# A change to a kernel

A Trainium2 kernel in Tile. Each change is traced through the code before it is run; then its result is given, and at the end why.

## The inputs

From the reference program:

~~~python
kernel_name = 'mk_conv_attn_hybrid_d2_conv_nchw128_f0ea8f'
~~~

The reference program's inputs, by name, type and shape:

~~~text
x: float32 [4, 128, 64, 64]
L0_conv_w_off: float32 [18, 128, 3, 3]
L0_conv_b_off: float32 [18]
L0_conv_w_mask: float32 [9, 128, 3, 3]
L0_conv_b_mask: float32 [9]
L0_conv_weight: float32 [128, 128, 3, 3]
L0_conv_bias: float32 [128]
L1_attn_rx_theta: float32 [8]
L1_attn_ry_theta: float32 [8]
L1_attn_w_comb: float32 [128, 128]
L1_attn_b_comb: float32 [128]
L1_attn_w1: float32 [512, 8]
L1_attn_b1: float32 [512]
L1_attn_w2: float32 [128, 512]
L1_attn_b2: float32 [128]
L1_attn_g1: float32 [128]
L1_attn_beta1: float32 [128]
L1_attn_g2: float32 [128]
L1_attn_beta2: float32 [128]
L1_ffn_router_w: float32 [128, 8]
L1_ffn_router_b: float32 [8]
L1_ffn_expert_w: float32 [8, 128, 128]
L1_ffn_expert_b: float32 [8, 128]
~~~

## The kernel

This version passes the check below. Parts that the changes do not touch are left out, as marked.

~~~python
import math
from contextlib import ExitStack
import concourse.bass as bass
import concourse.tile as tile
from concourse import mybir
from concourse.masks import make_identity
from concourse._compat import with_exitstack
F32 = mybir.dt.float32
I32 = mybir.dt.int32
F32R = mybir.dt.float32r
AF = mybir.ActivationFunctionType
ALU = mybir.AluOpType
AX = mybir.AxisListType
PE = mybir.EngineType.PE
DVE = mybir.EngineType.DVE
SP = mybir.EngineType.SP
POOL = mybir.EngineType.Pool
PSUM = bass.MemoryType.PSUM
DRAM = bass.MemoryType.DRAM
P = 128
C = 128
HH = 64
WW = 64
NPOS = HH * WW
NBLK = NPOS // P
CH = 512
NCH = NPOS // CH
KK = 9
HEADS = 16
HD = 8
NGRP = 4
FFN = 512
NE = 8
TW = WW + 3
LO = -2.0
HI = HH + 0.5
ROUND = 12582912.0
LAG = 2
LOTS = ([range(8)], [range(8)], [range(4), range(4, 8)], [[c] for c in range(8)])
NKT = 8
NP2 = 7
NV = 3
NF2 = 12
QW = 12
QG = 4 * QW
QR = HEADS * QW + 24
PI2_A = 6.28125
PI2_B = 2.0 * math.pi - PI2_A
SIN = (-0.1666666596354223, 0.00833324210801853, -0.00019822735835019672, 2.6347445557912756e-06)
class Beside:
    STEP = 1.82
    RATE = 0.44
    LATE = 0.50
    def __init__(self):
        self.now = self.credit = self.dve = self.pool = self.bank = 0.0
        self.lock = None
        self.rate = self.RATE
        self.queue = []
        self.deferred = []
    def later(self, when, emit):
        self.deferred.append((when, emit))
    def flush(self, until=None):
        while self.deferred:
            due = min(self.deferred, key=lambda d: d[0])
            if until is not None and due[0] > until:
                return
            self.deferred.remove(due)
            due[1]()
    def add(self, name, gen, rank, first=False):
        job = dict(name=name, gen=gen, rank=rank, late=not first, ready=self.now, need=None)
        if self._next(job):
            self.queue.append(job)
            self._sort()
    def _sort(self):
        self.queue.sort(key=lambda j: (j["rank"], j["late"]))
    def _next(self, job):
        job["need"] = next(job["gen"], None)
        return job["need"] is not None
    def _run(self, job):
        pe, dve, lat, hold, _ = job["need"]
        end = self.now
        if pe:
            end = self.now + 0.45 + pe
            self.credit -= pe
        if dve:
            self.dve = max(self.dve, end + (0.2 if pe else 0.0)) + dve
            end = self.dve
        if pe and hold is not None:
            self.bank = end
            self.lock = job if hold else None
        job["ready"] = end + lat if lat >= 0.0 and (pe or lat) else self.now
        self.floor = 0.0
        if not self._next(job):
            self.queue.remove(job)
        job["ready"] = max(job["ready"], self.floor)
    def _fits(self, job, backlog):
        pe, dve, lat, hold, after = job["need"]
        if max(job["ready"], after) > self.now + 0.3:
            return False
        if (dve or not pe) and self.dve - self.now > backlog:
            return False
        return not pe or hold is None or not (
            self.lock not in (None, job) or (self.lock is None and self.bank > self.now + 0.4)
        )
    def step(self, backlog):
        self.now += self.STEP
        self.flush(self.now)
        self.credit = min(self.credit + self.rate, self.RATE)
# ... lines 109 to 117 left out
    def rank(self, name, rank):
        for j in self.queue:
            if j["name"] == name:
                j["rank"] = rank
        self._sort()
    def has(self, name):
        return any(j["name"] == name for j in self.queue)
    def force(self, name):
        def begin(job):
            pe, dve, lat, hold, after = job["need"]
            return max(self.now, job["ready"], after, self.dve - 2.0, self.bank if pe else 0.0)
# ... lines 129 to 134 left out
        self.now = begin(job)
# ... lines 136 to 138 left out
    def gathered(self):
        self.pool = max(self.pool, self.now + 0.3) + 3.9
        return self.pool + 2.8
    def powered(self):
        self.pool = max(self.pool, self.dve + 0.2) + 1.1
        self.floor = self.pool + 0.3
    def drain(self, name=None):
        while True:
            self.flush()
            left = [j for j in self.queue if name is None or j["name"] == name]
            if not left:
                return
            job = left[0] if left[0]["need"][3] is None else self.lock or left[0]
            self._run(job)
FREE = -1.0
def need(pe=0.0, dve=0.0, lat=0.0, hold=False, after=0.0):
    return pe, dve, lat, hold, after
def ve(n, ops=1):
    return ops * (0.17 + n / 960.0)
MM256 = 0.44
MM128 = 0.23
def tr(n):
    return 0.13 + 0.115 * n
@with_exitstack
# ... lines 163 to 184 left out
):
    nc = tc.nc
    NB = x.shape[0]
    xf = x.rearrange("b c h w -> b c (h w)")
    of = out.rearrange("b c h w -> b c (h w)")
    cpool = ctx.enter_context(tc.tile_pool(name="const", bufs=1))
    big = ctx.enter_context(tc.tile_pool(name="big", bufs=1))
    work = ctx.enter_context(tc.tile_pool(name="work", bufs=2))
    dram = ctx.enter_context(tc.tile_pool(name="table", bufs=1, space=DRAM))
    ps_s = ctx.enter_context(tc.tile_pool(name="ps_s", bufs=3, space=PSUM))
    ps_a = ctx.enter_context(tc.tile_pool(name="ps_a", bufs=1, space=PSUM))
    ps_m = ctx.enter_context(tc.tile_pool(name="ps_m", bufs=1, space=PSUM))
    beside = Beside()
    prepared = {}
    progress = {}
    featuring = []
    alone = []
    def misc(name):
        if alone:
            return ps_s.tile([P, 2, 512], F32, tag="sc", name=name)[:, 0, :]
        return ps_m.tile([P, 512], F32, tag="misc", name=name)
    def by_columns(dst, lhsT, rhs, start, stop):
        for c in range(0, P, 32):
            nc.tensor.matmul(
                dst[c : c + 32], lhsT=lhsT[:, c : c + 32], rhs=rhs, start=start, stop=stop
            )
    ident = cpool.tile([P, P], F32, name="ident")
    make_identity(nc, ident)
    expo = cpool.tile([P, 4], F32, name="expo")
    nc.vector.memset(expo, -0.5)
    def load(ap, shape, name):
        t = cpool.tile(shape, F32, name=name)
        nc.scalar.dma_start(out=t, in_=ap)
        return t
    def load_bc(ap, n, name):
        t = cpool.tile([P, n], F32, name=name)
        nc.scalar.dma_start(out=t, in_=ap.to_broadcast([P, n]))
        return t
    gm = load(gmean, [P, P], "gm")
    NTAB = 2
    tabs = [dram.tile([TW * TW, 4 * C], F32, name=f"tab{i}") for i in range(NTAB)]
    zero = work.tile([P, 4, 4, P], F32, tag="et", name="zero", bufs=2)
    zero = zero.rearrange("p r h x -> p r (h x)")[:TW, :2]
    nc.gpsimd.memset(zero, 0.0)
    def borders(tab, queue):
        tv = tab.rearrange("(y x) c -> y x c", x=TW)
        for s in (0, TW - 2):
            queue.dma_start(out=tv[s : s + 2].rearrange("y x c -> x y c"), in_=zero)
            queue.dma_start(out=tv[2 : TW - 2, s : s + 2, :], in_=zero[: TW - 4])
    borders(tabs[0], nc.scalar)
    wom_sb = cpool.tile([P, KK, 32], F32, name="wom_sb")
    nc.vector.memset(wom_sb, 0.0)
    nc.scalar.dma_start(out=wom_sb[:, :, :27], in_=wom)
    bom_sb = cpool.tile([P, 1], F32, name="bom_sb")
# ... lines 239 to 249 left out
    vec_sb = cpool.tile([P, 6, C], F32, name="vec_sb")
# ... lines 251 to 253 left out
    rw_sb = cpool.tile([P, 32], F32, name="rw_sb")
# ... lines 255 to 259 left out
    w1_4 = work.tile([32, FFN], F32, tag="f2", name="w1_4", bufs=NF2)
    for i in range(4):
        nc.scalar.dma_start(out=w1_4[HD * i : HD * (i + 1), :], in_=w1)
    is_lo = cpool.tile([32, 1], F32, name="is_lo")
    is_hi = cpool.tile([32, 1], F32, name="is_hi")
    pick = ident[:32, :32].rearrange("p (r l d) -> p l r d", l=2, d=HD)
    w1_h = work.tile([32, FFN], F32R, tag="f2", name="w1_h", bufs=NF2)
    w1_x = cpool.tile([32, FFN], F32R, name="w1_x")
    down = cpool.tile([P, NE], F32, name="down")
    for e in range(NE):
        nc.vector.memset(down[:, e : e + 1], float(NE - e))
    def cosine(dst, a, n, r, cost):
        nc.vector.tensor_scalar(n, a, 1.0 / (2.0 * math.pi), ROUND, ALU.mult, ALU.add)
        nc.vector.tensor_scalar(n, n, ROUND, None, ALU.subtract)
        yield need(dve=2 * cost)
        for part in (PI2_A, PI2_B):
            nc.vector.scalar_tensor_tensor(a, n, -part, a, ALU.mult, ALU.add)
        yield need(dve=3 * cost)
        nc.vector.tensor_scalar(n, a, -1.0, -math.pi / 2.0, ALU.mult, ALU.add)
        nc.vector.scalar_tensor_tensor(a, a, -math.pi / 2.0, n, ALU.add, ALU.max)
        yield need(dve=2 * cost)
        nc.vector.tensor_tensor(n, a, a, ALU.mult)
        nc.vector.tensor_scalar(r, n, -SIN[-1], None, ALU.mult)
        yield need(dve=(len(SIN) - 1) * cost)
        for c in SIN[-2::-1]:
            nc.vector.scalar_tensor_tensor(r, r, -c, n, ALU.add, ALU.mult)
        yield need(dve=cost)
        nc.vector.scalar_tensor_tensor(dst, r, -1.0, a, ALU.add, ALU.mult)
    def rsqrt(dst, var, eps, n, tag):
        t = work.tile([P, n], F32, tag=tag, name=tag)
        nc.vector.tensor_scalar(t, var, eps, None, ALU.add)
        beside.later(
            beside.dve, lambda: nc.gpsimd.tensor_tensor(dst, t, expo[:, :n], ALU.pow)
        )
        beside.powered()
    cry = cpool.tile([P, HD], F32, name="cry")
    cry_n = cpool.tile([P, HD], F32, name="cry_n")
    cry_r = cpool.tile([P, HD], F32, name="cry_r")
    def settle():
        nc.vector.tensor_reduce(is_hi, pick[:, 0], AX.XY, ALU.add)
        nc.vector.tensor_reduce(is_lo, pick[:, 1], AX.XY, ALU.add)
        nc.vector.tensor_copy(w1_h, w1_4)
        nc.vector.tensor_tensor(w1_4, w1_4, w1_h.bitcast(F32), ALU.subtract)
        nc.vector.tensor_scalar(w1_h, w1_h.bitcast(F32), is_hi, None, ALU.mult)
        nc.vector.scalar_tensor_tensor(w1_x, w1_4, is_lo, w1_h.bitcast(F32), ALU.mult, ALU.add)
        for _ in cosine(cry, ry_sb, cry_n, cry_r, 0.0):
            pass
    NFX = 1
    fxs = []
    for i in range(NFX):
        t = big.tile([P, 4, QR], F32, name=f"fx{i}")
# ... lines 311 to 314 left out
    def parked(shape, name, n=2):
        return [
            [dram.tile(shape, F32, name=f"{name}{i}_{c}") for c in range(NCH)] for i in range(n)
        ]
# ... lines 319 to 325 left out
    smd = [dram.tile([32, KK, 4, 4, P], F32, name=f"smd{i}") for i in range(2)]
    etd = [
        [[dram.tile([P, 4, 4 * P], F32, name=f"etd{g}_{i}_{kt}") for kt in range(4)] for i in range(2)]
        for g in range(NGRP)
    ]
    def group_norm(b, xc, got):
        st = work.tile([P, 8, 6], F32, tag="gn_st", name=f"gn_st{b}")
        for i in range(8):
            yield need(dve=ve(512))
            nc.vector.bn_stats(st[:, i, :], xc[:, 512 * i : 512 * (i + 1)])
        yield need(dve=0.3, lat=0.3)
        mv = work.tile([P, 2], F32, tag="gn_mv", name=f"gn_mv{b}")
        nc.vector.bn_aggr(mv, st)
        yield need(pe=0.31, dve=0.4, lat=0.3)
        pm = misc(f"gn_pm{b}")
        nc.tensor.matmul(pm[:, 0:1], lhsT=gm, rhs=mv[:, 0:1], start=True, stop=True)
        mg = work.tile([P, 1], F32, tag="gn_mg", name=f"gn_mg{b}")
        nc.vector.tensor_copy(mg, pm[:, 0:1])
        d = work.tile([P, 1], F32, tag="gn_d", name=f"gn_d{b}")
        nc.vector.tensor_tensor(d, mv[:, 0:1], mg, ALU.subtract)
        nc.vector.scalar_tensor_tensor(d, d, d, mv[:, 1:2], ALU.mult, ALU.add)
        yield need(pe=0.31, dve=0.2, lat=0.2)
        pv = misc(f"gn_pv{b}")
        nc.tensor.matmul(pv[:, 0:1], lhsT=gm, rhs=d, start=True, stop=True)
        rs = work.tile([P, 1], F32, tag="gn_rs", name=f"gn_rs{b}")
        rsqrt(rs, pv[:, 0:1], 1e-5, 1, "gn_t")
        got.extend((mg, rs))
    def corner_table(b, xc, mg, rs, tab):
        tv = tab.rearrange("(y x) (k c) -> y x k c", x=TW, c=C)
        for ch in range(NBLK // 8):
# ... lines 356 to 358 left out
            tok = work.tile([P, 3, 4 * C], F32, tag="v", name=f"tok{b}_{ch}", bufs=NV)
            tok = tok.rearrange("p k (q c) -> p (k q) c", c=C)[:, :8]
            for i in range(0, 8, 4):
# ... lines 362 to 370 left out
                )
            def put(ch=ch, tok=tok):
                for par in range(2):
                    for k in range(4):
                        y0 = 16 * ch + par + 2 - k // 2
                        x0 = 2 - k % 2
                        queue = nc.scalar if b == 0 and k % 2 else nc.sync
                        queue.dma_start(
                            out=tv[y0 : y0 + 15 : 2, x0 : x0 + WW, k].rearrange("y x c -> x y c"),
                            in_=tok[WW * par : WW * (par + 1)],
                        )
            beside.later(beside.dve, put)
    def offsets(b, xn, idx, wt):
        xn3 = xn.rearrange("p (h w) -> p h w", w=WW)
        HB = NBLK // 2
        for half in range(2):
            blk = slice(HB * half, HB * (half + 1))
            def temp(name, n):
                return work.tile([P, HB, n], F32, tag="p2", name=f"{name}{b}_{half}", bufs=NP2)
# ... lines 390 to 407 left out
            oc = work.tile([P, 512], F32, tag="p2", name=f"oc{b}_{half}", bufs=NP2)
# ... lines 409 to 435 left out
            def of_axis(t, a):
                return t.rearrange("p j (k a) -> p j k a", a=2)[:, :, :, a]
            nc.vector.tensor_scalar(mk, mk, 1.0, None, ALU.add)
            nc.vector.reciprocal(mk, mk)
            nc.vector.tensor_scalar(
                ix, of_axis(fl, 0), float(TW), 2.0 * TW + 2.0, ALU.mult, ALU.add
            )
            nc.vector.tensor_tensor(idx[:, blk, :], ix, of_axis(fl, 1), ALU.add)
# ... lines 444 to 452 left out
    def deform(b, tab, idx, wt):
        AHEAD = NV - 1
        units = [
            (ch, kg, j) for ch in range(NCH) for kg in range(3) for j in range(4 * ch, 4 * ch + 4)
        ]
        def gather(_, kg, j):
            v = work.tile([P, 3, 4 * C], F32, tag="v", name=f"v{b}_{j}_{kg}", bufs=NV)
            for k in range(3):
                kk = 3 * kg + k
                nc.gpsimd.indirect_dma_start(
                    out=v[:, k, :], out_offset=None, in_=tab,
                    in_offset=bass.IndirectOffsetOnAxis(ap=idx[:, j, kk : kk + 1], axis=0),
                )
            return v, beside.gathered()
        sent = 0.0
        ahead = [gather(*units[n]) for n in range(AHEAD)]
        for n, (ch, kg, j) in enumerate(units):
            progress[b] = 0.1 + 0.9 * n / len(units)
            v, landed = ahead.pop(0)
            v4 = v.rearrange("p k (q c) -> p (k q) c", c=C)
            w12 = wt[:, j, 3 * kg : 3 * kg + 3, :].rearrange("p k q -> p (k q)")
            yield need(dve=ve(1536), after=landed)
            nc.vector.tensor_tensor(v4, v4, w12[:, :, None].to_broadcast([P, 12, C]), ALU.mult)
            yield need(dve=ve(768) + ve(384))
            nc.vector.tensor_tensor(v[:, :, : 2 * C], v[:, :, : 2 * C], v[:, :, 2 * C :], ALU.add)
            nc.vector.tensor_tensor(v[:, :, :C], v[:, :, :C], v[:, :, C : 2 * C], ALU.add)
            yield need(dve=ve(384))
            if j % 4 == 0:
                beside.flush(sent)
                tr9 = work.tile([P, 3, 4, 4, 32], F32, tag="tr", name=f"tr{b}_{ch}_{kg}", bufs=1)
            for k in range(3):
                nc.vector.transpose(
                    out=tr9[:, k, :, j % 4, :],
                    in_=v[:, k, :C].rearrange("p (c i) -> p c i", i=32),
                )
            if n + AHEAD < len(units):
                beside.later(beside.dve, lambda u=units[n + AHEAD]: ahead.append(gather(*u)))
            if j % 4 < 3:
                continue
            while kg == 0 and len(featuring) > 1:
                yield need(lat=1.0)
            def put(ch=ch, kg=kg, tr9=tr9):
                for o in range(4):
                    nc.sync.dma_start(
                        out=smd[ch % 2][:, 3 * kg : 3 * kg + 3, :, o].rearrange(
                            "i k c n -> i (k c) n"
                        ),
                        in_=tr9[32 * o : 32 * (o + 1)].rearrange("p k c j t -> p (k c) (j t)"),
                    )
            sent = beside.dve
            beside.later(sent, put)
            if kg == 2:
                while featuring:
                    yield need(lat=1.0)
                featuring.append(True)
                beside.later(
                    beside.dve + 0.1,
                    lambda ch=ch: beside.add("prepare", convolved(b, ch), 0.5, True),
                )
        while featuring:
            yield need(lat=1.0)
    def convolved(b, ch):
        xr = work.tile([P, CH], F32, tag="p2", name=f"xr{b}_{ch}", bufs=NP2)
        nc.sync.dma_start(out=xr, in_=xf[b, :, CH * ch : CH * (ch + 1)])
        yield need(lat=2.5)
        sT = big.tile([P, KK, CH], F32, tag="xs", name=f"sT{b}_{ch}")
        def get(kg):
            for c in range(4):
                nc.sync.dma_start(
                    out=sT[32 * c : 32 * (c + 1), 3 * kg : 3 * kg + 3],
                    in_=smd[ch % 2][:, 3 * kg : 3 * kg + 3, c].rearrange("i k o n -> i k (o n)"),
                )
        get(0)
        yield need(lat=6.0)
        for k in range(KK):
            if k in (1, 4):
                get((k + 2) // 3)
            for hf in range(2):
                last = k == KK - 1 and hf == 1
                yield need(pe=MM256, dve=ve(128, 4) if last else 0.0, lat=0.2 if last else FREE, hold=not last)
                if k == 0 and hf == 0:
                    po = misc(f"conv_ps{b}_{ch}")
                by_columns(
                    po[:, 256 * hf : 256 * (hf + 1)], wconv_sb[:, k, :],
                    sT[:, k, 256 * hf : 256 * (hf + 1)], k == 0 and hf == 0, last,
                )
        for o in range(4):
# ... lines 540 to 543 left out
            )
        yield need(pe=tr(4), dve=ve(512))
        pt = misc(f"x2_ps{b}_{ch}")
        for k in range(4):
            nc.tensor.transpose(pt[:, P * k : P * (k + 1)], xr[:, P * k : P * (k + 1)], ident)
        x2 = work.tile([P, 4, C], F32, tag="p2", name=f"x2_{b}_{ch}", bufs=NP2)
        nc.vector.tensor_copy(x2, pt.rearrange("p (i c) -> p i c", c=C))
        beside.later(beside.dve, lambda: nc.sync.dma_start(out=x2d[b][ch], in_=x2))
        mean = work.tile([P, 4], F32, tag="lt_m", name=f"mean{b}_{ch}")
        rstd = work.tile([P, 4], F32, tag="lt_r", name=f"rstd{b}_{ch}")
        yield from features(b, ch, x2, mean, rstd)
    def layer_norm_stats(src, mean, rstd, tag):
        mv = work.tile([P, 4, 2], F32, tag=f"{tag}_mv", name=f"{tag}_mv")
        for i in range(4):
            if i % 2 == 0:
                yield need(dve=2 * (ve(128) + 0.15))
            st = work.tile([P, 6], F32, tag=f"{tag}_st", name=f"{tag}_st", bufs=4)
            nc.vector.bn_stats(st, src[:, i, :])
            nc.vector.bn_aggr(mv[:, i, :], st)
        yield need(dve=0.2, lat=0.2)
        nc.vector.tensor_copy(mean, mv[:, :, 0])
        rsqrt(rstd, mv[:, :, 1], 1e-5, 4, f"{tag}_t")
    def normalized(dst, src, mean, rstd):
        for i in range(4):
            nc.vector.tensor_scalar(
                dst[:, i, :], src[:, i, :], mean[:, i : i + 1], rstd[:, i : i + 1],
                ALU.subtract, ALU.mult,
            )
    def features(b, ch, x2, mean, rstd):
        yield from layer_norm_stats(x2, mean, rstd, "lt")
        def temp(name, shape=(P, 4 * C), dt=F32):
            return work.tile(list(shape), dt, tag="p2", name=f"{name}{b}_{ch}", bufs=NP2)
        fx, f4 = fxs[ch % NFX]
        xt, a, n, r = temp("xt"), temp("ra"), temp("rn"), temp("rr")
        yield need(dve=ve(128, 4))
        normalized(xt.rearrange("p (i c) -> p i c", c=C), x2, mean, rstd)
        beside.later(
            beside.dve,
            lambda: nc.sync.dma_start(out=xtd[b][ch].rearrange("p i c -> p (i c)"), in_=xt),
        )
        yield need(dve=ve(512, 2))
# ... lines 585 to 590 left out
        yield need(dve=ve(64, 7))
# ... lines 592 to 594 left out
        yield need(dve=ve(64, 7), lat=0.2)
        nc.vector.tensor_tensor(q8[:, :, :, 1], c8[:, :, :, 0], c8[:, :, :, 1], ALU.mult)
        for d in range(2, HD):
            nc.vector.tensor_tensor(q8[:, :, :, d], q8[:, :, :, d - 1], c8[:, :, :, d], ALU.mult)
        beside.later(beside.dve, lambda: nc.gpsimd.tensor_copy(f4[:, :, :, :HD], q8))
        def put_values():
            for g in range(NGRP):
                nc.sync.dma_start(out=fqd[b % 2][ch][g], in_=fx[:, :, QG * g : QG * (g + 1) + 24])
        beside.later(beside.dve + 2.0, put_values)
        yield need(pe=tr(4), dve=ve(512, 2))
        pt = misc(f"fT_ps{b}_{ch}")
        for i in range(4):
# ... lines 607 to 609 left out
        nc.vector.tensor_tensor(lo.bitcast(F32R), pt, hi, ALU.subtract)
        def put(part, fT):
            kd = kTd[b % 2][ch].rearrange("(h l r d) n -> l r h d n", l=2, r=2, d=HD)
            qd = qTd[b % 2][ch].rearrange("(h r l d) n -> l r h d n", l=2, r=2, d=HD)
            for rep in range(2):
                nc.sync.dma_start(out=kd[part, rep], in_=fT)
                nc.sync.dma_start(out=qd[part, rep], in_=fT)
        beside.later(beside.dve - ve(512), lambda: put(0, hi))
        beside.later(beside.dve, lambda: put(1, lo))
        prepared[b, ch] = beside.dve + 7.0
        featuring.clear()
    def prepare(b):
        xs = big.tile([P, KK, CH], F32, tag="xs", name=f"xc{b}")
        xc = xs.rearrange("p k n -> p (k n)")[:, :NPOS]
        for i in range(4):
            nc.sync.dma_start(
                out=xc[:, 1024 * i : 1024 * (i + 1)], in_=xf[b, :, 1024 * i : 1024 * (i + 1)]
            )
        tab = tabs[b % NTAB]
        yield need(lat=8.0)
        got = []
        yield from group_norm(b, xc, got)
        yield from corner_table(b, xc, *got, tab)
        idx = work.tile([P, NBLK, KK], I32, tag="idx", name=f"idx{b}", bufs=1)
        wt = work.tile([P, NBLK, KK, 4], F32, tag="wt", name=f"wt{b}", bufs=1)
        yield from offsets(b, xc, idx, wt)
        if b == 0:
            settle()
            borders(tabs[1], nc.sync)
        yield from deform(b, tab, idx, wt)
    def bc4(v):
        return v[:, None, :].to_broadcast([P, 4, C])
    def temp2(name, shape=(P, 4, C)):
        return work.tile(list(shape), F32, tag="f2", name=name, bufs=NF2)
    def transposed(src, tag, got):
        yield need(pe=tr(4), dve=ve(512), lat=0.2)
        pt = misc(f"{tag}_ps")
        for i in range(4):
            nc.tensor.transpose(pt[:, P * i : P * (i + 1)], src[:, i, :], ident)
        t = temp2(f"{tag}T", (P, 512))
        nc.vector.tensor_copy(t, pt)
        got.append(t)
    def attention_out(b, ch, r, aT, a4):
        yield need(dve=ve(512))
        nc.vector.tensor_tensor(r, r, bc4(b_comb), ALU.add)
        yield need(dve=ve(512), lat=0.2)
# ... lines 656 to 665 left out
        m = work.tile([P, 4], F32, tag="ln_m", name=f"m1{b}_{ch}")
        rs = work.tile([P, 4], F32, tag="ln_r", name=f"r1{b}_{ch}")
        yield from layer_norm_stats(r, m, rs, "ln")
        yield need(dve=ve(128, 4))
        normalized(a4, r, m, rs)
        yield need(dve=ve(512, 2), lat=0.2)
        nc.vector.tensor_tensor(a4, a4, bc4(g1), ALU.mult)
        nc.vector.tensor_tensor(a4, a4, bc4(beta1), ALU.add)
    def feed_forward(b, ch, x4, a4):
        z3 = [
            work.tile([P, 4, HD], F32, tag=f"zf{k}", name=f"zf{k}{b}_{ch}") for k in range(3)
        ]
        zf = z3[0]
        yield need(dve=3 * ve(32))
        nc.vector.tensor_copy(zf, a4[:, :, :HD])
        yield from cosine(zf, *z3, ve(32))
        zx = work.tile([P, 4, 4, HD], F32, tag="zx", name=f"zx{b}_{ch}")
        yield need(dve=ve(32, 4), lat=0.2)
# ... lines 684 to 686 left out
        nc.vector.tensor_copy(zx[:, :, 1::2, :], zx[:, :, 0::2, :])
        yield need(pe=tr(4), dve=ve(512), lat=0.2)
        pz = misc(f"z_ps{b}_{ch}")
        for i in range(4):
# ... lines 691 to 693 left out
        zT = work.tile([32, 512], F32R, tag="f2", name=f"zT{b}_{ch}", bufs=NF2)
# ... lines 695 to 703 left out
        yield need(dve=ve(512))
# ... lines 705 to 717 left out
        m = work.tile([P, 4], F32, tag="ln_m", name=f"m2{b}_{ch}")
        rs = work.tile([P, 4], F32, tag="ln_r", name=f"r2{b}_{ch}")
        yield from layer_norm_stats(a4, m, rs, "ln")
        yield need(dve=ve(128, 4))
        normalized(a4, a4, m, rs)
        yield need(dve=ve(512, 2))
        nc.vector.tensor_tensor(a4, a4, bc4(g2), ALU.mult)
        nc.vector.tensor_tensor(a4, a4, bc4(beta2), ALU.add)
        yield need(dve=ve(512))
        nc.vector.tensor_tensor(x4, x4, a4, ALU.add)
    def experts(b, ch, x4):
        m = work.tile([P, 4], F32, tag="ln_m", name=f"m3{b}_{ch}")
        rs = work.tile([P, 4], F32, tag="ln_r", name=f"r3{b}_{ch}")
        yield from layer_norm_stats(x4, m, rs, "ln")
        yield need(dve=ve(128, 4), lat=0.2)
# ... lines 733 to 737 left out
        def small(name, n=NE):
            return work.tile([P, 4, n] if n > 1 else [P, 4], F32, tag=name, name=f"{name}{b}_{ch}")
        def bcx(t):
            return t[:, :, None].to_broadcast([P, 4, NE])
# ... lines 742 to 744 left out
        yield need(pe=MM128, dve=ve(128), lat=0.2)
# ... lines 746 to 751 left out
        lT = work.tile([P, P], F32, tag="lT", name=f"lT{b}_{ch}")
        nc.vector.tensor_copy(lT, pl[:, :P])
        yield need(pe=tr(1), dve=ve(32, 3), lat=2.0)
# ... lines 755 to 776 left out
        yield need(dve=ve(32, 3), lat=0.2)
# ... lines 778 to 780 left out
        yield need(pe=tr(4), dve=ve(512), lat=0.2)
# ... lines 782 to 796 left out
        for i in range(4):
            ws = [temp2(f"eo{b}_{ch}_{i}_{hf}") for hf in range(2)]
            for hf in range(2):
                for part in range(2):
                    yield need(pe=MM256, dve=ve(512) if part else 0.0, lat=FREE, hold=not part)
                    if part == 0:
                        pe = misc(f"e_ps{b}_{ch}_{i}_{hf}")
                    e0 = 4 * hf + 2 * part
                    by_columns(
                        pe[:, 256 * part : 256 * (part + 1)], uT[:, P * i : P * (i + 1)],
                        ew_sb[:, e0 : e0 + 2, :].rearrange("p e c -> p (e c)"), True, True,
                    )
# ... lines 809 to 820 left out
        yield from transposed(x4, f"y{b}_{ch}", got)
        y = got.pop()
        beside.later(
            beside.dve,
            lambda: nc.sync.dma_start(out=of[b, :, CH * ch : CH * (ch + 1)], in_=y),
        )
    def finish(b, ch):
        x4 = temp2(f"x4_{b}_{ch}")
        nc.sync.dma_start(out=x4, in_=x2d[b][ch])
        rows = atd[b][ch].rearrange("g (h d) n -> (g h) d n", d=32)
        aT = temp2(f"aT{b}_{ch}", (P, CH))
        nc.sync.dma_start(out=aT, in_=rows[:, :HD])
        rd = work.tile([P, CH // HD], F32, tag="rd", name=f"rd{b}_{ch}")
        nc.sync.dma_start(out=rd, in_=rows[:, HD].rearrange("h (q n) -> h q n", q=HD))
        r = temp2(f"r{b}_{ch}")
        nc.sync.dma_start(out=r, in_=xtd[b][ch])
        yield need(lat=4.0)
        yield need(dve=0.6, lat=0.1)
        nc.vector.reciprocal(rd, rd)
        yield need(lat=3.5)
        nc.sync.dma_start(out=rdd[b][ch].rearrange("h q n -> (h q) n"), in_=rd)
        yield need(lat=6.0)
        a4 = temp2(f"a4_{b}_{ch}")
        nc.sync.dma_start(
            out=a4.rearrange("p i c -> p (i c)"),
            in_=rdd[b][ch].rearrange("h q n -> h (q n)")[:, None, :].to_broadcast([HEADS, HD, CH]),
        )
        yield from attention_out(b, ch, r, aT, a4)
        yield from feed_forward(b, ch, x4, a4)
        yield from experts(b, ch, x4)
    def park_context(b, g, sc, cu):
        def put():
            nc.sync.dma_start(out=atd[b][sc][g], in_=cu)
            groups[b, sc] = groups.get((b, sc), 0) + 1
            if groups[b, sc] == NGRP:
                done.append((b, sc))
                if len(active) < 2:
                    beside.add("finish", finishing(), 1 + len(active))
        beside.later(beside.dve, put)
    def turn(es, run, t):
        b, g, sc = runs[run][:3]
        kt = t % 4
        st = work.tile([P, 4, 4, P], F32, tag="st", name=f"st{run}_{t}", bufs=2)
        beside.dve = max(beside.dve, beside.now + 0.9)
        for pr in range(2):
            nc.vector.transpose(
                out=st[:, :, 2 * pr : 2 * pr + 2, :].rearrange("p o h (q j) -> p o (h q) j", j=32),
                in_=es[pr].rearrange("p h (q o i) -> p o (h q) i", o=4, i=32),
            )
            beside.dve += ve(1024)
        def move(out):
            for r in range(4):
                nc.sync.dma_start(
                    out=out[r], in_=st[32 * r : 32 * (r + 1)].rearrange("p o h x -> p o (h x)")
                )
        def put():
            e = turned_tile(run + 1, kt)
            for r in range(4):
                for o in range(4):
                    nc.sync.dma_start(
                        out=e[32 * o : 32 * (o + 1), r].rearrange("p h x -> p (h x)"),
                        in_=st[32 * r : 32 * (r + 1), o].rearrange("p h x -> p (h x)"),
                    )
            fetched[run + 1, kt] = e, beside.now + 9.0
        def park():
            move(etd[g][sc % 2][kt].rearrange("(o i) r x -> r i o x", i=32))
            turning.discard((g, sc % 2, kt))
        if takes.get(run + 1) == run:
            beside.later(beside.dve, lambda: granted(put))
        else:
            turning.add((g, sc % 2, kt))
            beside.later(beside.dve, park)
    def turned_tile(run, kt):
        return work.tile([P, 4, 4, P], F32, tag="et", name=f"et{run}_{kt}", bufs=2)
    room = [2]
    asking = []
    def granted(emit):
        if room[0]:
            room[0] -= 1
            emit()
        else:
            asking.append(emit)
    def returned():
        if asking:
            asking.pop(0)()
        else:
            room[0] += 1
    def fetch(run, kt):
        giver = takes[run]
        g, par = runs[giver][1], runs[giver][2] % 2
        if (g, par, kt) in turning:
            beside.flush()
        e = turned_tile(run, kt)
        nc.sync.dma_start(
            out=e.rearrange("p r h x -> p (r h x)"),
            in_=etd[g][par][kt].rearrange("p r x -> p (r x)"),
        )
        fetched[run, kt] = e, beside.now + 12.0
    def from_turned(run, acc):
        b, g, sc = runs[run][:3]
        qf = keys[b, g, sc - 1][1]
        for kt in range(4):
            while (run, kt) not in fetched:
                yield need(lat=1.0)
            e, landed = fetched.pop((run, kt))
            for half in range(2):
                yield need(pe=MM256, hold=None, after=landed)
                for t in (2 * half, 2 * half + 1):
                    for h in range(4):
                        nc.tensor.matmul(
                            acc[32 * h : 32 * (h + 1), P * kt : P * (kt + 1)],
                            lhsT=qf[:, t, QW * h : QW * h + 32],
                            rhs=e[:, :, h, 32 * t : 32 * (t + 1)],
                            start=False, stop=False,
                        )
            returned()
    keys, queries = {}, {}
    turning = set()
    fetched = {}
    groups, done, active = {}, [], []
    def finishing():
        active.append(True)
        while done:
            yield from finish(*done.pop(0))
        active.pop()
    def load_keys(b, g, c):
        k = work.tile([P, CH], F32R, tag="kT", name=f"kT{b}_{g}_{c}", bufs=NKT)
        nc.sync.dma_start(out=k.bitcast(F32), in_=kTd[b % 2][c][P * g : P * (g + 1)])
        q = work.tile([P, 4, QG + 24], F32, tag="qf", name=f"qf{b}_{g}_{c}", bufs=NKT)
        nc.sync.dma_start(out=q, in_=fqd[b % 2][c][g])
        keys[b, g, c] = (k, q)
    def load_queries(run):
        b, g, sc = runs[run][:3]
        if run not in queries and (b, sc) in prepared:
            q = work.tile([P, CH], F32R, tag="qT", name=f"qT{run}", bufs=3)
            nc.sync.dma_start(out=q.bitcast(F32), in_=qTd[b % 2][sc][P * g : P * (g + 1)])
            queries[run] = q
    def scores(run, t):
        b, g = runs[run][:2]
        ps = [
            ps_s.tile([P, 2, 512], F32, tag="sc", name=f"sc{run}_{t}_{pr}") for pr in range(2)
        ]
        kT, qT = keys[b, g, t // 4][0], queries[run]
        for i in range(4):
            h = 32 * i
            nc.tensor.matmul(
                ps[i // 2][:, i % 2, :],
                lhsT=kT[h : h + 32, P * (t % 4) : P * (t % 4 + 1)],
                rhs=qT[h : h + 32, :],
                start=True, stop=True,
            )
        es = []
        for pr in range(2):
            e = work.tile([P, 2, 512], F32, tag="e", name=f"e{run}_{t}_{pr}", bufs=6)
# ... lines 975 to 977 left out
    def context(acc, run, t, es):
        b, g, _, ts, _ = runs[run]
        qf = keys[b, g, t // 4][1]
        for h in range(4):
            nc.tensor.matmul(
                acc[32 * h : 32 * (h + 1), :],
                lhsT=qf[:, t % 4, QW * h : QW * h + 32],
                rhs=es[h // 2][:, h % 2, :],
                start=(t == ts[0]), stop=(t == ts[-1]),
            )
    WHOLE, FIRST, MORE, LAST = range(4)
    every = range(NBLK)
    runs = []
    gives, takes = set(), {}
    for c in range(NCH):
        last = c == NCH - 1
        for sc in range(c):
            runs.append((0, 0, sc, range(4 * c, 4 * c + 4), LAST if last else MORE))
        runs.append((0, 0, c, range(4 * c + 4), WHOLE if last else FIRST))
    made = {}
    for b in range(NB):
        for part in LOTS[b]:
            for g in range(NGRP):
                for sc in part:
                    if (b, g) == (0, 0):
                        continue
                    taken = every[4 * sc - 4 : 4 * sc] if sc > 0 else ()
                    shared = every[4 * sc + 4 : 4 * sc + 8] if sc < NCH - 1 else ()
                    ts = [t for t in every if t not in taken and t not in shared]
                    near, own = sc + 1 in part, len(ts)
                    for i, t in enumerate(shared):
                        ts.insert(own - 12 + 4 * i if near else 3 + 7 * i, t)
                        gives.add((len(runs), t))
                    if taken:
                        takes[len(runs)] = made[b, g, sc - 1]
                    made[b, g, sc] = len(runs)
                    runs.append((b, g, sc, ts, WHOLE))
    steps = [(run, t) for run, r in enumerate(runs) for t in r[3]]
    ends = [0]
    for r in runs:
        ends.append(ends[-1] + len(r[3]))
    of_batch = {runs[i][0]: ends[i + 1] for i in range(len(runs))}
    parts = {}
    arrival = [0.0]
    def at_hand(step):
        run, t = steps[step]
        b, g, sc = runs[run][:3]
        if (b, g) == (0, 0):
            for c in (sc, t // 4):
                if prepared.get((b, c), beside.now + 1.0) > beside.now:
                    return False
                if (b, g, c) not in keys:
                    load_keys(b, g, c)
                    arrival[0] = beside.now + 5.0
            if run not in queries:
                load_queries(run)
                arrival[0] = max(arrival[0], beside.now + 3.5)
            return arrival[0] <= beside.now
        load_queries(run)
        return True
    def left(run, c):
        ts = runs[run][3]
        used = [i for i, t in enumerate(ts) if t // 4 == c]
        return used[-1] if used else len(ts) - 6
    es = []
    moved = [0] * len(runs)
    n = issued = begun = 0
    beside.rate = 1.0
    with tc.manual_schedule(engines={PE, DVE, SP, POOL}):
        alone.append(True)
        beside.add("prepare", prepare(0), 2)
        while (0, 0) not in prepared:
            beside.force("prepare")
        beside.flush()
        alone.clear()
        while n < len(steps):
            if issued < len(steps) and issued <= n + LAG and at_hand(issued):
                es.append(scores(*steps[issued]))
                issued += 1
            elif issued <= n:
                if beside.has("prepare"):
                    beside.force("prepare")
                else:
                    beside.now += beside.STEP
                    beside.flush(beside.now)
                continue
            run, t = steps[n]
            b, g, sc, ts, kind = runs[run]
            following = runs[run + 1] if run + 1 < len(runs) else None
            at = n - ends[run]
            streaming = (b, g) == (0, 0)
            for m in (n, n + 1):
                if m < issued and steps[m] in gives:
                    gives.remove(steps[m])
                    turn(es[m - n], *steps[m])
            if streaming:
                backlog = 1.5
            else:
                backlog = 0.4 if at >= len(ts) - 3 else 3.2
            if b + 1 < NB:
                share = (n - begun) / (of_batch[b] - 80 - begun)
                beside.rank("prepare", 2 if progress.get(b + 1, 0.0) > share else 0.5)
            beside.step(backlog)
            if issued <= n + LAG and issued < len(steps) and at_hand(issued):
                continue
            if t == ts[0]:
                acc = ps_a.tile([P, 512], F32, tag="acc", name=f"acc{run}")
                if not beside.has("prepare") and b + 1 < NB and (b + 1, 0) not in prepared:
                    beside.rate = beside.RATE
                    begun = n
                    beside.add("prepare", prepare(b + 1), 2)
            if following:
                if following[0] != b and at == 0:
                    beside.drain("prepare")
                if at == min(4, len(ts) - 1):
                    load_queries(run + 1)
                while following[:2] != (b, g) and moved[run] < NCH and left(run, moved[run]) <= at:
                    beside.later(
                        beside.now + 1.2 * beside.STEP,
                        lambda k=(*following[:2], moved[run]): load_keys(*k),
                    )
                    moved[run] += 1
                if takes.get(run + 1, run) != run and at == len(ts) - 5:
                    for kt in range(4):
                        granted(lambda r=run + 1, kt=kt: fetch(r, kt))
            if at == len(ts) - 1:
                beside.drain("turned")
            context(acc, run, t, es.pop(0))
            n += 1
            if at == 0 and run in takes:
                beside.add("turned", from_turned(run, acc), -1)
            if at < len(ts) - 1:
                continue
            beside.dve = max(beside.dve, beside.now + 1.9) + ve(512)
            if kind == FIRST:
                parts[sc] = temp2(f"part{sc}", (P, 512))
                nc.vector.tensor_copy(parts[sc], acc)
            elif kind == MORE:
                nc.vector.tensor_tensor(parts[sc], parts[sc], acc, ALU.add)
            else:
                cu = work.tile([P, 512], F32, tag="cu", name=f"cu{run}")
                if kind == LAST:
                    nc.vector.tensor_tensor(cu, parts.pop(sc), acc, ALU.add)
                else:
                    nc.vector.tensor_copy(cu, acc)
                park_context(b, g, sc, cu)
        alone.append(True)
        beside.drain()
def host_layout(i):
    import numpy as np
    def a(name):
        return np.asarray(i[name])
    def taps(w):
        return w.transpose(1, 2, 3, 0).reshape(C, KK, -1)
    def row(name):
        return a(name).reshape(1, -1)
# ... lines 1134 to 1138 left out
    ch = np.arange(C)
# ... lines 1140 to 1167 left out
def kernel(**inputs):
# ... lines 1169 to 1174 left out
    for name, t in host_layout(inputs).items():
        arrays[f"in_{name}_dram"] = t
        args.append(
            nc.dram_tensor(
# ... lines 1179 to 1182 left out
    args.append(nc.dram_tensor("out_0_dram", shape, F32, kind="ExternalOutput").ap())
# ... lines 1184 to 1188 left out
~~~

## The check

Each version is built for the chip and then run in the instruction-level simulator with its race detector on. The run must end, and the outputs must be finite and agree with the reference within bounds. A version can fail by a data race, a semaphore race, a deadlock, NaN or inf, wrong values, a read of memory that it has not written, or a refusal by the build. The simulator fills memory that was never written with NaN and refuses most reads of bytes that still belong to an earlier tile. Tile gives a tile its slot at its first write; tiles of one tag take their slots in the order in which the code first writes them, while other ready work may be reordered; a deadlock over slots is found when the kernel is built.

## Change 1, to the kernel above

~~~diff
--- before.py
+++ after.py
@@ -37,10 +37,10 @@
 ROUND = 12582912.0
 LAG = 2
 LOTS = ([range(8)], [range(8)], [range(4), range(4, 8)], [[c] for c in range(8)])
-NKT = 8
 NP2 = 7
 NV = 3
-NF2 = 12
+NF2 = 11
+NST = 3
 QW = 12
 QG = 4 * QW
 QR = HEADS * QW + 24
@@ -223,10 +223,10 @@
     gm = load(gmean, [P, P], "gm")
     NTAB = 2
     tabs = [dram.tile([TW * TW, 4 * C], F32, name=f"tab{i}") for i in range(NTAB)]
-    zero = work.tile([P, 4, 4, P], F32, tag="et", name="zero", bufs=2)
-    zero = zero.rearrange("p r h x -> p r (h x)")[:TW, :2]
-    nc.gpsimd.memset(zero, 0.0)
     def borders(tab, queue):
+        zero = work.tile([P, 4, 4, P], F32, tag="st", name="zero", bufs=NST)
+        zero = zero.rearrange("p r h x -> p r (h x)")[:TW, :2]
+        nc.gpsimd.memset(zero, 0.0)
         tv = tab.rearrange("(y x) c -> y x c", x=TW)
         for s in (0, TW - 2):
             queue.dma_start(out=tv[s : s + 2].rearrange("y x c -> x y c"), in_=zero)
@@ -479,7 +479,7 @@
             yield need(dve=ve(384))
             if j % 4 == 0:
                 beside.flush(sent)
-                tr9 = work.tile([P, 3, 4, 4, 32], F32, tag="tr", name=f"tr{b}_{ch}_{kg}", bufs=1)
+                tr9 = work.tile([P, 4, 4, 4, 32], F32, tag="st", name=f"tr{b}_{ch}_{kg}", bufs=NST)
             for k in range(3):
                 nc.vector.transpose(
                     out=tr9[:, k, :, j % 4, :],
@@ -497,7 +497,7 @@
                         out=smd[ch % 2][:, 3 * kg : 3 * kg + 3, :, o].rearrange(
                             "i k c n -> i (k c) n"
                         ),
-                        in_=tr9[32 * o : 32 * (o + 1)].rearrange("p k c j t -> p (k c) (j t)"),
+                        in_=tr9[32 * o : 32 * (o + 1), :3].rearrange("p k c j t -> p (k c) (j t)"),
                     )
             sent = beside.dve
             beside.later(sent, put)
@@ -524,9 +524,11 @@
                 )
         get(0)
         yield need(lat=6.0)
+        get(1)
+        yield need(lat=4.0)
         for k in range(KK):
-            if k in (1, 4):
-                get((k + 2) // 3)
+            if k == 2:
+                get(2)
             for hf in range(2):
                 last = k == KK - 1 and hf == 1
                 yield need(pe=MM256, dve=ve(128, 4) if last else 0.0, lat=0.2 if last else FREE, hold=not last)
@@ -616,7 +618,7 @@
                 nc.sync.dma_start(out=qd[part, rep], in_=fT)
         beside.later(beside.dve - ve(512), lambda: put(0, hi))
         beside.later(beside.dve, lambda: put(1, lo))
-        prepared[b, ch] = beside.dve + 7.0
+        prepared[b, ch] = beside.dve + 9.0
         featuring.clear()
     def prepare(b):
         xs = big.tile([P, KK, CH], F32, tag="xs", name=f"xc{b}")
@@ -626,6 +628,8 @@
                 out=xc[:, 1024 * i : 1024 * (i + 1)], in_=xf[b, :, 1024 * i : 1024 * (i + 1)]
             )
         tab = tabs[b % NTAB]
+        if b == 1:
+            borders(tab, nc.sync)
         yield need(lat=8.0)
         got = []
         yield from group_norm(b, xc, got)
@@ -635,7 +639,6 @@
         yield from offsets(b, xc, idx, wt)
         if b == 0:
             settle()
-            borders(tabs[1], nc.sync)
         yield from deform(b, tab, idx, wt)
     def bc4(v):
         return v[:, None, :].to_broadcast([P, 4, C])
@@ -860,7 +863,7 @@
     def turn(es, run, t):
         b, g, sc = runs[run][:3]
         kt = t % 4
-        st = work.tile([P, 4, 4, P], F32, tag="st", name=f"st{run}_{t}", bufs=2)
+        st = work.tile([P, 4, 4, P], F32, tag="st", name=f"st{run}_{t}", bufs=NST)
         beside.dve = max(beside.dve, beside.now + 0.9)
         for pr in range(2):
             nc.vector.transpose(
@@ -868,28 +871,15 @@
                 in_=es[pr].rearrange("p h (q o i) -> p o (h q) i", o=4, i=32),
             )
             beside.dve += ve(1024)
-        def move(out):
+        turned = etd[g][sc % 2][kt].rearrange("(o i) r x -> r i o x", i=32)
+        def put():
             for r in range(4):
                 nc.sync.dma_start(
-                    out=out[r], in_=st[32 * r : 32 * (r + 1)].rearrange("p o h x -> p o (h x)")
+                    out=turned[r], in_=st[32 * r : 32 * (r + 1)].rearrange("p o h x -> p o (h x)")
                 )
-        def put():
-            e = turned_tile(run + 1, kt)
-            for r in range(4):
-                for o in range(4):
-                    nc.sync.dma_start(
-                        out=e[32 * o : 32 * (o + 1), r].rearrange("p h x -> p (h x)"),
-                        in_=st[32 * r : 32 * (r + 1), o].rearrange("p h x -> p (h x)"),
-                    )
-            fetched[run + 1, kt] = e, beside.now + 9.0
-        def park():
-            move(etd[g][sc % 2][kt].rearrange("(o i) r x -> r i o x", i=32))
             turning.discard((g, sc % 2, kt))
-        if takes.get(run + 1) == run:
-            beside.later(beside.dve, lambda: granted(put))
-        else:
-            turning.add((g, sc % 2, kt))
-            beside.later(beside.dve, park)
+        turning.add((g, sc % 2, kt))
+        beside.later(beside.dve, put)
     def turned_tile(run, kt):
         return work.tile([P, 4, 4, P], F32, tag="et", name=f"et{run}_{kt}", bufs=2)
     room = [2]
@@ -915,7 +905,7 @@
             out=e.rearrange("p r h x -> p (r h x)"),
             in_=etd[g][par][kt].rearrange("p r x -> p (r x)"),
         )
-        fetched[run, kt] = e, beside.now + 12.0
+        fetched[run, kt] = e, beside.now + 16.0
     def from_turned(run, acc):
         b, g, sc = runs[run][:3]
         qf = keys[b, g, sc - 1][1]
@@ -936,6 +926,7 @@
             returned()
     keys, queries = {}, {}
     turning = set()
+    coming = {}
     fetched = {}
     groups, done, active = {}, [], []
     def finishing():
@@ -944,11 +935,12 @@
             yield from finish(*done.pop(0))
         active.pop()
     def load_keys(b, g, c):
-        k = work.tile([P, CH], F32R, tag="kT", name=f"kT{b}_{g}_{c}", bufs=NKT)
+        k = work.tile([P, CH], F32R, tag=f"kT{c}", name=f"kT{b}_{g}_{c}", bufs=1)
         nc.sync.dma_start(out=k.bitcast(F32), in_=kTd[b % 2][c][P * g : P * (g + 1)])
-        q = work.tile([P, 4, QG + 24], F32, tag="qf", name=f"qf{b}_{g}_{c}", bufs=NKT)
+        q = work.tile([P, 4, QG + 24], F32, tag=f"qf{c}", name=f"qf{b}_{g}_{c}", bufs=1)
         nc.sync.dma_start(out=q, in_=fqd[b % 2][c][g])
         keys[b, g, c] = (k, q)
+        coming.pop((b, g, c), None)
     def load_queries(run):
         b, g, sc = runs[run][:3]
         if run not in queries and (b, sc) in prepared:
@@ -1004,9 +996,8 @@
                     taken = every[4 * sc - 4 : 4 * sc] if sc > 0 else ()
                     shared = every[4 * sc + 4 : 4 * sc + 8] if sc < NCH - 1 else ()
                     ts = [t for t in every if t not in taken and t not in shared]
-                    near, own = sc + 1 in part, len(ts)
                     for i, t in enumerate(shared):
-                        ts.insert(own - 12 + 4 * i if near else 3 + 7 * i, t)
+                        ts.insert(3 + 7 * i, t)
                         gives.add((len(runs), t))
                     if taken:
                         takes[len(runs)] = made[b, g, sc - 1]
@@ -1028,19 +1019,21 @@
                     return False
                 if (b, g, c) not in keys:
                     load_keys(b, g, c)
-                    arrival[0] = beside.now + 5.0
+                    arrival[0] = beside.now + 8.0
             if run not in queries:
                 load_queries(run)
                 arrival[0] = max(arrival[0], beside.now + 3.5)
             return arrival[0] <= beside.now
         load_queries(run)
+        if (b, g, t // 4) in coming:
+            beside.flush(coming[b, g, t // 4])
         return True
     def left(run, c):
         ts = runs[run][3]
         used = [i for i, t in enumerate(ts) if t // 4 == c]
         return used[-1] if used else len(ts) - 6
     es = []
-    moved = [0] * len(runs)
+    moved = [set() for _ in runs]
     n = issued = begun = 0
     beside.rate = 1.0
     with tc.manual_schedule(engines={PE, DVE, SP, POOL}):
@@ -1086,22 +1079,26 @@
                     beside.rate = beside.RATE
                     begun = n
                     beside.add("prepare", prepare(b + 1), 2)
+            if at == len(ts) - 1:
+                beside.drain("turned")
             if following:
                 if following[0] != b and at == 0:
                     beside.drain("prepare")
                 if at == min(4, len(ts) - 1):
                     load_queries(run + 1)
-                while following[:2] != (b, g) and moved[run] < NCH and left(run, moved[run]) <= at:
-                    beside.later(
-                        beside.now + 1.2 * beside.STEP,
-                        lambda k=(*following[:2], moved[run]): load_keys(*k),
-                    )
-                    moved[run] += 1
-                if takes.get(run + 1, run) != run and at == len(ts) - 5:
+                if following[:2] != (b, g):
+                    for c in range(NCH):
+                        if c in moved[run] or left(run, c) > at:
+                            continue
+                        if run in takes and c == sc - 1 and beside.has("turned"):
+                            continue
+                        moved[run].add(c)
+                        k = (*following[:2], c)
+                        coming[k] = beside.now + 1.2 * beside.STEP
+                        beside.later(coming[k], lambda k=k: load_keys(*k))
+                if run + 1 in takes and at == len(ts) - 5:
                     for kt in range(4):
                         granted(lambda r=run + 1, kt=kt: fetch(r, kt))
-            if at == len(ts) - 1:
-                beside.drain("turned")
             context(acc, run, t, es.pop(0))
             n += 1
             if at == 0 and run in takes:
~~~

### Trace

1. The hunks in order.
- Constants: `NKT` removed, `NF2` 12 to 11 (tag "f2"), `NST = 3`.
- `zero` moves into `borders`, from tag "et" to "st".
- `tr9` moves from tag "tr" (bufs 1) to "st", shape [P,4,4,4,32]; `put` reads `:3`.
- `convolved`: `get(1)` comes before the loop, `get(2)` at k == 2.
- Model times: `prepared` +9, `fetched` +16, `arrival` +8.
- `borders(tabs[1])` moves to the head of `prepare(1)`.
- `turn`: `st` has 3 slots; every turned tile goes through DRAM `etd`.
- `load_keys`: tags `kT{c}`, `qf{c}`, one slot each; `coming` is added.
- `shared` tiles always sit at `3 + 7 * i`.
- `at_hand` flushes a pending key load.
- Main loop: `drain("turned")` moves up, key moves go per chunk, `fetch` runs for every taking run.

2. SBUF per partition. "f2" loses 2048 B. "tr" goes, 3·4·4·32·4 = 6144 B. "st" gains one slot of 8192 B. The net change is 0. The keys keep 8 slots each. No tag equals an old one: `kT0..7` and `qf0..7` are new names.

3. Is `zero` written before each read? Each `borders` call does its own `memset` of `[:TW, :2]`, which is 67 × 2 × 512. It reads the same view, and `[:TW - 4]` of it. `tabs[1]` is first gathered from in `deform(1)`, after `borders` in `prepare(1)`. The GpSimd memset targets SBUF, which is legal. The border DMAs precede the overlapping `corner_table` writes in program order, and Tile tracks the write-after-write.

4. `tr9`: writes cover k = 0..2 and all four j. The read takes `:3`, so plane 3 is never touched. `(k c)` merges, since the k stride of 512 is 4 × 128, the c stride.

5. Can tag "st" run out of slots in program order? `tr9` is held from j%4 == 0 until its deferred `put`. `beside.flush(sent)` emits the previous `put` before the next `tr9`, so one is open at most. A `st` tile is held until its `put` at `beside.dve`. Gives are now 7 steps apart (positions 3, 10, 17, 24), against 4 for the near case before. The backlog is gated at 3.2 and a step is 1.82, so the deferral is a few steps and well under 7 × 1.82 = 12.7. `zero` has its readers emitted at once. At worst `tr9`, `st` and `zero` are open together, which is 3 = NST.

6. `convolved`: k = 0..2 need `get(0)`, k = 3..5 need `get(1)` (before the loop), and k = 6..8 need `get(2)`, issued at k = 2. All of them precede their matmuls. The `smd` reads only move earlier. `convolved` is added at `beside.dve + 0.1`, later than the kg = 2 `put` at `sent`, and `flush` takes the smallest time first.

7. The order `ts`. For sc = 0 there are 28 own tiles, and inserts at 3, 10, 17, 24 give length 32. For a middle sc there are 24 own tiles, so the lengths before each insert are 24, 25, 26, 27, and position 24 is valid; the length is 28. For sc = 7 nothing is shared and the length is 28. Positions 0 and last are own tiles, so `start` and `stop` still fall on real steps.

8. Is `etd` read before it is written? Take a middle run with takes[run+1] == run, length 28. The fetch point is at = 23. `turn` fires for m in (n, n+1), so position 24 is turned at at = 23 if it is issued (LAG = 2 has issued it), before the fetch in the same trip. At at = 23, `granted` starts kt = 0 and 1 at most (room 2). kt = 2 and 3 go to `asking` and are started by `returned()` inside `from_turned(run + 1)`, which begins after run+1's first step. The puts for kt = 0 and 1 come from positions 3 and 10. If a put is still pending, `turning` holds the key and `fetch` flushes. For sc = 0 the fetch point is 27, past 24.

9. If `from_turned(run)` is still unfinished at at = 23, its `returned()` pops the `asking` entries in order: its own kt 2 and 3, then the next run's kt 0 and 1. Four returns cannot reach the next run's kt 3 early: room is 0 with two tiles out, and the returns total four against two own entries plus kt 0 and 1. Each `turned_tile` therefore has a freed "et" slot in program order. The removed direct path used the same `granted` count.

10. Write-after-read on `etd[g][sc % 2]`. Run sc writes parity sc%2, run sc+1 reads it, and run sc+2 rewrites it. The reads are emitted before `drain("turned")` ends run sc+1. Across lots, with b = 2 and sc = 3, the reader (g, sc = 4) comes before (g, sc = 5) rewrites parity 1. A new batch starts long after the last read. `drain("turned")` can spin only if a fetch was never issued; `run + 1 in takes` now covers all takers.

11. Key slots, one per chunk. The load of the next group's chunk c is meant to be emitted after every reader of the old tile. `left(run, c)` is the last position that uses c. The load is deferred by 1.2 steps, and `context` at that position is emitted in the same trip. Could a flush emit it earlier? `fetch` may flush at at = len−5 before `context`. For a middle run, position 23 is the first tile of the last own chunk: own indices 20..23 sit at 23, 25, 26, 27, and chunk index 16..19 ends at 22. No chunk ends at 23, so nothing is scheduled whose reader is still pending. With sc = 0, position 27 ends a chunk (own index 23), but kt 0 and 1 were put long before, so `fetch` does not flush there.

12. The `qf` read by `from_turned` is chunk sc − 1. The `beside.has("turned")` test holds that move back. At the last step, `drain("turned")` now runs first, so all chunks are moved by at = len−1.

13. The scores of the next run are issued up to 2 steps ahead, for its first chunk: 0, or 1 when sc = 1. Following runs with a new (b, g) start at sc = 0 or 4 (b = 2), or any c (b = 3, same sc or sc+1). For b = 3 with sc = 1, chunk 0 is held back, but the next g starts at chunk 1, which ends early. For sc = 1 followed by (g = 0, sc = 2), the first tile is chunk 0. It is held at least until the "turned" job ends, which has rank −1. The lines of `step` are left out. A late finish would leave a stale `keys[3, 0, 0]` entry. `coming` is flushed in `at_hand` once it is scheduled.

14. `NF2 = 11`. Two `finishing` jobs, the `parts` tiles and the `w1` tiles share "f2". The lines of `attention_out`, `feed_forward` and `experts` that allocate are partly left out, so the peak cannot be counted. The printed lines show no cycle.

15. Weighing. No certain fault is shown by the printed lines. The possible ones, in order, are a slot deadlock on "f2" at 11 or on "st", then a stale key in step 13. The riskiest new access is the `fetch` of `etd` right after the giving run. It is closed by `if (g, par, kt) in turning: beside.flush()` and by `granted`, which delays kt 2 and 3. The forecast is a pass.

Verdict before the run: it passes the check (chance of passing: 66 in 100).

### Result

The version deadlocked.

~~~text
DeadlockException: Deadlock detected!
Tile qf3_1_6_85979 (needed by I-85980, InstDMACopy from kernel.py::941) is waiting for a slot of tag 'qf6' of pool 'work' (bufs=1); all of that tag's slots are held by qf3_0_6_85174.
If the tiles on a line above must be live at the same time, raise bufs= for their tag or give some of them another tag.
  line 1181, in kernel: with _tile.TileContext(nc) as tc:
~~~

## Trying a fix

`qf3_1_6` waits for the single `qf6` slot, held by `qf3_0_6`, the tile loaded for run (3, 0, 6). Chunk 6 of run (3, 3, 6) is last used at position 27, so its successor's load is deferred to 1.2 steps later. Run (3, 0, 7) advances one step, reaches at == 0 and adds `from_turned`, whose `keys[b, g, sc - 1]` still yields the old tile. That late reader keeps the slot from `qf3_1_6`, whose blocked DMA stands ahead of later loads. Formerly `drain("turned")` followed the moves and its `flush()` emitted the load; the change moved it above them. `at_hand` flushes only the scores' chunk. A repair must emit the pending load before `from_turned` looks it up. Flushing there also covers a chunk held back until position 27, and keeps the drain before the moves.

~~~diff
--- before.py
+++ after.py
@@ -1103,4 +1103,6 @@
             n += 1
             if at == 0 and run in takes:
+                if (b, g, sc - 1) in coming:
+                    beside.flush(coming[b, g, sc - 1])
                 beside.add("turned", from_turned(run, acc), -1)
             if at < len(ts) - 1:
~~~

The flush loads the new `qf3_0_6` before `from_turned` reads the dictionary. By then every context of run (3, 3, 6) and its turned job are emitted, so the slot can turn over. No tile or byte is added. Other deferred work due within about 0.4 of a time unit is emitted slightly earlier. The remaining risk is a later fault in the last runs or the tail, on "f2" with 11 slots or in numbers, that this deadlock hid. Chance of passing: 86 in 100.

The patched version passed the check.

The run confirms that emitting the pending load before `from_turned` takes its tile removes the deadlock, and that the tail hid no second fault in the check; the patched version was not run on a chip. It cures the fault and keeps the whole change. It gives up a little deferral: work due up to that load's time is emitted slightly sooner. A chunk held back until position 27 was not tested alone.

## Why change 1 failed

The deciding rule comes from the message and Tile's slot handling: a tile holds its slot until its last access has finished, here its last reader, so with bufs=1 a reader that captured the old tile blocks the next load. The capture happens at once, because `beside.add` runs the generator to its first `yield`. Before the change the lookup was the same, and the `self.flush()` that opens `drain` protected it.

On a chip. The build stops while the instructions are being ordered, so no program exists and nothing reaches a chip.

The trace in hindsight. Step 12 stopped short: "`drain("turned")` now runs first, so all chunks are moved by at = len−1". The sentence holds, but a moved chunk is only scheduled with `later`, not yet loaded. The step checked that the old `qf` outlives `from_turned`, not that the new one is in `keys` when the next `from_turned` starts.

Three printed facts would have shown the gap: `drain` opens with `self.flush()`, `add` calls `_next` at once, and 1.2 × 1.82 = 2.184 exceeds one `STEP` of 1.82. Step 11 placed the last four own indices at 23, 25, 26 and 27 but never set sc = 6, where they are the chunk that run (3, 0, 7) captures.

Step 13 raised a stale `keys` entry only for `scores` and relied on `at_hand`, which does not look at chunk sc − 1. Step 15 was false in saying that the printed lines show no certain fault, and it ranked the `fetch` of `etd` as the riskiest access. One part is left out: lines 109 to 117, the rest of `step`. That they do not emit the pending load early is inferred from the printed `self.flush(self.now)` and agrees with the patched run. The counts of steps 2, 7 and 11 hold. The other suspects, `NF2 = 11`, tag "st" and `keys[3, 0, 0]`, stand unchanged in the patched version.

To carry over. When a call that flushes deferred work is moved, list the deferred loads it used to emit, and check every reader that looks a tile up by a reused key, at each group or lot boundary, for the old tile. With a one-slot tag, a stale handle holds the slot past the next load.
